# A change to a kernel

A Trainium2 kernel in raw Bass. Each change is traced through the code before it is run; then its result is given, and at the end why.

## The inputs

From the reference program:

~~~python
kernel_name = 'mk_vit_tower_d1_tok_img768_r4_48a25b'
~~~

The reference program's inputs, by name, type and shape:

~~~text
x: float32 [64, 3, 96, 96]
L0_tok_conv_w: float32 [192, 3, 16, 16]
L0_tok_conv_b: float32 [192]
L0_tok_pos_table: float32 [1024, 192]
L0_attn_Wq: float32 [192, 192]
L0_attn_Wk: float32 [192, 192]
L0_attn_bk: float32 [192]
L0_attn_Wv: float32 [192, 192]
L0_attn_bv: float32 [192]
L0_attn_gq: float32 [192]
L0_attn_gk: float32 [192]
L0_attn_Wo: float32 [192, 192]
L0_attn_bo: float32 [192]
L0_ffn_Ws: float32 [192, 9]
L0_ffn_bs: float32 [9]
L0_ffn_W1: float32 [9, 192, 768]
L0_ffn_b1: float32 [9, 768]
L0_ffn_W2: float32 [9, 768, 192]
L0_ffn_b2: float32 [9, 192]
~~~

## The kernel

This version passes the check below. Parts that the changes do not touch are left out, as marked.

~~~python
from contextlib import ExitStack
import concourse.bass as bass
from concourse import mybir
F32 = mybir.dt.float32
I32 = mybir.dt.int32
ALU = mybir.AluOpType
ACT = mybir.ActivationFunctionType
AX = mybir.AxisListType
P = 128
IMAGES, CHANNELS, SIDE = 64, 3, 96
PATCH = 16
GRID = SIDE // PATCH
SEQ = GRID * GRID
TOKENS = IMAGES * SEQ
TILES = TOKENS // P
D = 192
DB = D - P
PIXELS = CHANNELS * PATCH * PATCH
KC = PIXELS // P
HEADS, HD = 12, 16
HEADS_A = P // HD
PAIRS = HEADS // 2
DFF = 768
FC = DFF // P
FH = DFF // 2
EXPERTS = 9
EPS = 1e-5
GROUPS = (TOKENS + EXPERTS * (P - 1)) // P
AHEAD = 8
ROW = D + 2
# ... lines 31 to 36 stand in the diff
POS_TABLE_SIDE = 32
CONSTS = {}
_at = 0
for _name, _n in (("ident", P), ("before", P), ("ones", P), ("first", EXPERTS), ("thresholds", TILES),
                  ("groups", GROUPS), ("keep", TE), ("heads_a", HEADS_A), ("heads_b", HEADS - HEADS_A),
                  ("parity", 2)):
    CONSTS[_name] = (_at, _at + _n)
    _at += _n
NCONST = _at
def tile_at(i, k):
    return 2 * i + k, k % 2, i + k // 2
def vit_kernel(nc, patches, conv_w, conv_b, pos, w_qkv, w_o, gq, gk, w_router, w1, w1_rest, w2, b2, consts, ids, out):
    packed = nc.dram_tensor("packed_tokens", (GROUPS * P, ROW), F32, kind="Internal").ap()
    v_dram = nc.dram_tensor("v_rows", (TOKENS, D), F32, kind="Internal").ap()
    v_by_image = v_dram.rearrange("(n k) d -> k n d", k=SEQ)
    with ExitStack() as ctx:
# ... lines 53 to 56 left out
        bank = [ctx.enter_context(nc.psum_tensor(f"bank{i}", [P, 512], F32)) for i in range(8)]
# ... lines 58 to 60 left out
        B2 = sb("B2", EXPERTS * D)
        H = sb("H", TILES * D)
        QK = sb("QK", 4 * TOKENS)
# ... lines 64 to 66 left out
        NEGHALF = sb("NEGHALF", 2)
# ... lines 68 to 75 left out
        def const(name, rows=P):
            a, b = CONSTS[name]
            return CST[0:rows, a:b]
# ... lines 79 to 85 left out
        PT = [cut(KC * P) for _ in range(2)]
        CW = cut(KC * D)
        WQKV = [cut(3 * D) for _ in range(2)]
        XN = [cut(D) for _ in range(2)]
        QKN = [cut(2 * D) for _ in range(2)]
        VST = [cut(D) for _ in range(2)]
        marks[0] = 0
        HT = [cut(DFF) for _ in range(2)]
# ... lines 94 to 103 left out
        KR = ring(0, nk)
        SB = ring(2 * nk, ns)
        PR = ring(2 * (nk + ns), ns)
        W1R = ring(0, 2 * DFF)
        XTF = ring(4 * DFF, 2 * P)
        XT = [sb(f"XT{i}", 2 * P) for i in range(2)]
        V2 = [sb(f"V2{i}", STEP_IMAGES * D) for i in range(2)]
        VS = [sb(f"VS{i}", STEP_IMAGES * D) for i in range(2)]
        NP2 = STEP_IMAGES * PAIRS
        MX = sb("MX", NP2)
        SM = sb("SM", NP2)
        RC = sb("RC", NP2)
        R2 = sb("R2", 2 * NP2)
        GAIN = sb("GAIN", 4)
        GM = sb("GM", HEADS)
        STH = sb("STH", 6)
        STQK = sb("STQK", 12)
        MVH = [sb(f"MVH{i}", 2) for i in range(2)]
        MVQK = [sb(f"MVQK{i}", 4) for i in range(2)]
        RSH = [sb(f"RSH{i}", 1) for i in range(2)]
        RSQK = [sb(f"RSQK{i}", 2) for i in range(2)]
        VE = sb("VE", 3)
# ... lines 126 to 129 left out
        QA, QB = QK[:, 0:TOKENS], QK[:, TOKENS:2 * TOKENS]
# ... lines 131 to 133 left out
        consts_in = sem("consts_in")
        pos_in = [sem(f"pos_in{i}") for i in range(2)]
        gains_in = sem("gains_in")
        patch_w_in = sem("patch_w_in")
        mixer_w_in = sem("mixer_w_in")
        expert_w_in = sem("expert_w_in")
        patch_in = [sem(f"patch_in{i}") for i in range(2)]
        gains_ready = sem("gains_ready")
        set_up = sem("set_up")
        h_set = sem("h_set")
        conv_done = sem("conv_done")
        h_added = sem("h_added")
        h_stats = sem("h_stats")
        h_aggr = sem("h_aggr")
        h_rstd = sem("h_rstd")
        xn_ready = sem("xn_ready")
        h_plus_xn = sem("h_plus_xn")
        xt_transposed = sem("xt_transposed")
        xt_copied = sem("xt_copied")
        qk_done = sem("qk_done")
        v_done = sem("v_done")
        v_copied = sem("v_copied")
        v_stored = [sem(f"v_stored{i}") for i in range(2)]
        qk_stats = sem("qk_stats")
        qk_aggr = sem("qk_aggr")
        qk_rstd = sem("qk_rstd")
        qk_normed = sem("qk_normed")
        qkT_done = sem("qkT_done")
        qkT_copied = sem("qkT_copied")
        waited = sem("waited")
        ve_h = sem("ve_h")
        ve_qk = sem("ve_qk")
        kr_ready = sem("kr_ready")
        scores_done = sem("scores_done")
        max_ready = sem("max_ready")
        s_shifted = sem("s_shifted")
        exp_done = sem("exp_done")
        denom = sem("denom")
        v2_in = [sem(f"v2_in{i}") for i in range(2)]
        vs_ready = sem("vs_ready")
        pv_done = sem("pv_done")
        o_copied = sem("o_copied")
# ... lines 176 to 203 left out
        packed_zeroed = sem("packed_zeroed")
# ... lines 205 to 208 left out
        id_ready = sem("id_ready")
        y_biased = sem("y_biased")
        y_scaled = sem("y_scaled")
        y_added = [sem(f"y_added{i}") for i in range(2)]
        base_ready = sem("base_ready")
        out_stored = [sem(f"out_stored{i}") for i in range(4)]
# ... lines 215 to 231 stand in the diff
        def _(sp):
            def h_rows(t0, t1):
                return slice(t0 * D, t1 * D)
            sp.dma_start(PT[0], patches[0]).then_inc(patch_in[0], 16)
            sp.dma_start(CW, conv_w).then_inc(patch_w_in, 16)
            sp.dma_start(PT[1], patches[1]).then_inc(patch_in[1], 16)
            sp.dma_start(CB[:], conv_b).then_inc(pos_in[0], 16)
            sp.dma_start(H[:, h_rows(0, FIRST_ROWS)], pos[:, h_rows(0, FIRST_ROWS)]).then_inc(pos_in[0], 16)
            sp.dma_start(CST[:], consts).then_inc(consts_in, 16)
            sp.dma_start(WQKV[0], w_qkv[0:P]).then_inc(patch_w_in, 16)
            sp.dma_start(WQKV[1][0:DB + 1], w_qkv[P:D + 1]).then_inc(patch_w_in, 16)
            def load_patch(t, par):
                sp.wait_ge(conv_done, t - 1)
                sp.dma_start(PT[par], patches[bass.ds(t, 1)].rearrange("a p n -> (a p) n")).then_inc(patch_in[par], 16)
            def store_v(t, par):
                sp.wait_ge(v_copied, t + 1)
                sp.dma_start(v_dram[bass.ds(t * P, P)], VST[par]).then_inc(v_stored[par], 16)
            def load_up(e):
                cols = bass.ds(e * DFF, DFF)
                sp.dma_start(W1A[:, cols], w1[:, cols]).then_inc(expert_w_in, 16)
                sp.dma_start(W1B[0:DB + 1, cols], w1_rest[:, cols]).then_inc(expert_w_in, 16)
# ... lines 253 to 295 stand in the diff
            for r in range(2):
                sp.dma_start(XF[r], packed[r * P:r * P + P]).then_inc(xr_in[r], 16)
            sp.dma_start(SLOT_ROWS[:, :].rearrange("p (g w) -> p g w", w=2),
                         packed.rearrange("(g p) w -> p g w", p=P)[:, :, D:ROW]).then_inc(slot_rows_in, 16)
            for t in range(TILES):
                sp.wait_ge(base_ready, t + 1)
                sp.dma_start(out[t * P:t * P + P], BASE[t % 4]).then_inc(out_stored[t % 4], 16)
            with sp.Fori(0, (GROUPS - 2) // 2) as i:
                for u in range(2):
                    sp.wait_ge(ffn_t_done, TILES + 2 * i + u + 1)
                    sp.dma_start(XF[u], packed[bass.ds((2 * i + u + 2) * P, P)]).then_inc(xr_in[u], 16)
            for ring4 in range(4):
                sp.wait_ge(out_stored[ring4], 16 * len(range(ring4, TILES, 4)))
            for par in range(2):
                sp.wait_ge(y_added[par], 16 * GROUPS // 2)
        @block.tensor
        def _(pe):
            ident = const("ident")
# ... lines 314 to 323 stand in the diff
                pe.transpose(dst[:, 0:P], src[:, 0:P], ident)
                return pe.transpose(dst[0:DB, P:2 * P], src[:, P:D], ident)
# ... lines 326 to 369 stand in the diff
                for n in range(STEP_IMAGES):
                    for j in range(PAIRS):
                        if j < HEADS_A // 2:
                            at = n * HEADS_A * SEQ + j * K2
                            keys, queries = ka[:, at:at + K2], QA[:, bass.ds(a * STEP_TOKENS + n * SEQ, SEQ)]
                        else:
# ... lines 376 to 385 stand in the diff
                    for j in range(PAIRS):
# ... lines 387 to 403 stand in the diff
                if k >= 1:
                    pe.wait_ge(h2_added, t)
                o = OR[par]
                pe.matmul(bank[0][:, 0:D], o[:, 0:P], WO[:, 0:D], start=True, stop=False)
                pe.matmul(bank[0][:, 0:D], o[0:DB + 1, P:2 * P], WO[0:DB + 1, D:2 * D], start=False, stop=True).then_inc(w_done, 1)
            def ffn_transpose(n, par, guard):
                if guard:
                    pe.wait_ge(ffn_xt, n)
                transpose_tile(XF[par], bank[4]).then_inc(ffn_t_done, 1)
            def ffn_up(n, par, first, rest, guard):
                pe.wait_ge(ffn_xt, n + 1)
                x = XTF[par]
                for c in range(FC):
                    g, at = c // (FC // 2), c % (FC // 2) * P
                    if guard and at == 0:
                        pe.wait_ge(gelu_done, 2 * n - 1 + g)
                    pe.matmul(bank[2 + g][:, at:at + P], first[:, c * P:c * P + P], x[:, 0:P], start=True, stop=False)
                    last = pe.matmul(bank[2 + g][:, at:at + P], rest[0:DB + 1, c * P:c * P + P], x[0:DB + 1, P:2 * P],
# ... lines 422 to 424 left out
            def ffn_down(n, par, expert, guard):
                if guard:
                    pe.wait_ge(y_used, n - 1)
                for c in range(FC):
                    if c % (FC // 2) == 0:
                        pe.wait_ge(gelu_done, 2 * n + 1 + c // (FC // 2))
                    last = pe.matmul(bank[5 + par][:, 0:D], HT[par][:, c * P:c * P + P], W2[:, bass.ds((expert * FC + c) * D, D)],
# ... lines 432 to 440 left out
            def mixer_step(i, ks):
                kw, k1, kr, kt, kf, kh = ks
# ... lines 443 to 476 left out
            def group_step(i, ks):
                kt, kf, kh = ks
# ... lines 479 to 486 left out
                if kh is not None:
                    n, par, half = tile_at(i, kh)
                    expert = pe.value_load(GROUP_EXPERT[0:1, bass.ds(n, 1)], min_val=0, max_val=EXPERTS - 1)
                    ffn_down(TILES + n, par, expert, True)
            pe.wait_ge(groups_ready, 1)
            two_by_two(pe, group_step, (0, 1, 2), GROUPS)
        @block.scalar
        def _(act):
# ... lines 495 to 540 stand in the diff
                    if guard and g == 0:
                        act.wait_ge(y_done, n - 1)
                    act.activation(HT[par][:, g * FH:g * FH + FH], bank[2 + g][:, 0:FH], ACT.Gelu).then_inc(gelu_done, 1)
            def copy_xf(n, par, guard):
                act.wait_ge(ffn_t_done, n + 1)
                if guard:
                    act.wait_ge(f1_done, 2 * (n - 1))
                copy_xt(XTF[par], bank[4]).then_inc(ffn_xt, 1)
            def mixer_step(i, ks):
                ko, kx, kt, kg = ks
                if ko is not None:
                    t, par, half = tile_at(i, ko)
                    if ko >= 2:
                        act.wait_ge(w_done, t - 1)
                    act.activation(OR[par][:, 0:P], QA[:, bass.ds(t * P, P)], ACT.Copy)
                    act.activation(OR[par][0:DB, P:2 * P], QB[0:DB, bass.ds(t * P, P)], ACT.Copy).then_inc(or_ready, 1)
# ... lines 557 to 568 left out
            def exp_logits(s):
                if s == TILES + 1:
                    act.wait_ge(log_shifted, 1)
                    act.activation(RT[:, 3 * TE:4 * TE], RT[:, 2 * TE:3 * TE], ACT.Exp).then_inc(log_exp, 1)
            act.wait_ge(o_copied, STEPS + 2)
            act.wait_ge(set_up, 6)
            two_by_two(act, mixer_step, (0, 1, AHEAD, AHEAD + 1), TILES, exp_logits)
            def group_step(i, ks):
                kx, kg = ks
# ... lines 578 to 580 left out
                if kx is not None:
                    n, par, half = tile_at(i, kx)
                    copy_xf(TILES + n, par, True)
            two_by_two(act, group_step, (0, 1), GROUPS)
        @block.vector
        def _(dve):
            def norm(dst, src, mv, rstd):
                return dve.tensor_scalar(dst, src, mv[:, 0:1], rstd, ALU.subtract, ALU.mult)
            for par in range(2):
                dve.memset(XT[par][DB:DB + 1, P:2 * P], 1.0).then_inc(set_up, 1)
            dve.wait_ge(consts_in, 16)
            dve.wait_ge(gains_in, 64)
            dve.tensor_scalar(GM[:, 0:HEADS_A], const("heads_a"), GAIN[:, 0:1], GAIN[:, 1:2], ALU.mult, ALU.mult)
# ... lines 594 to 601 stand in the diff
                    if kn >= 2:
                        dve.wait_ge(xt_transposed, t - 1)
                        dve.wait_ge(h_plus_xn, t - 1)
                    norm(XN[par], H[:, bass.ds(t * D, D)], MVH[par], RSH[par][:, 0:1]).then_inc(xn_ready, 1)
                if kq is not None:
# ... lines 607 to 676 stand in the diff
                    t, par, half = tile_at(i, kn)
                    dve.wait_ge(h2_rstd, t + 1)
                    if kn >= 2:
                        dve.wait_ge(xt1_done, t - 1)
                        dve.wait_ge(xn2_saved, t - 1)
                    norm(XR[par], H[:, bass.ds(t * D, D)], MVH[par], RSH[par][:, 0:1]).then_inc(xn2_ready, 1)
                if kl is not None:
                    t, par, half = tile_at(i, kl)
                    dve.wait_ge(router_done, t + 1)
                    dve.tensor_copy(LOG[:, bass.ds(t * EXPERTS, EXPERTS)], bank[7][:, 0:EXPERTS]).then_inc(log_copied, 1)
                if kw is not None:
                    t, par, half = tile_at(i, kw)
                    dve.wait_ge(w_done, t + 1)
                    h = H[:, bass.ds(t * D, D)]
                    dve.tensor_tensor(h, bank[0][:, 0:D], h, ALU.add).then_inc(h2_added, 1)
                    dve.wait_ge(h2_added, t + 1)
                    ride(dve)
                    dve.bn_stats(STH[:, :], h).then_inc(h2_stats, 1)
# ... lines 695 to 724 left out
            counts, running, before = te(4), te(5), te(6)
# ... lines 726 to 730 left out
                then(dve.tensor_tensor(by_tile(scratch), by_tile(scratch), over_t(const("first")), ALU.mult))
                then(dve.reduce_max(pick, by_tile(scratch), axis=AX.X))
                dve.tensor_tensor(by_tile(onehot), over_t(const("first")), over_e(pick), ALU.is_equal).then_inc(chosen, 1)
# ... lines 734 to 801 left out
            def group_step(i, ks):
                kw, kh = ks
# ... lines 804 to 806 left out
                if kh is not None:
# ... lines 808 to 814 left out
                    dve.tensor_scalar(YR[par], YR[par], SLOT_ROWS[:, bass.ds(n * 2, 1)], None, ALU.mult).then_inc(y_scaled, 1)
# ... lines 816 to 824 left out
        def _(pool):
            pool.memset(NEGHALF[:, :], -0.5).then_inc(zeroed, 1)
            pool.memset(SB[0][:, 0:D + 1], 0.0).then_inc(zeroed, 1)
            pool.memset(SB[0][:, D + 1:ROW].bitcast(I32), TOKENS).then_inc(zeroed, 1)
            def add_bias(t0, t1):
                h = H[:, t0 * D:t1 * D].rearrange("p (t d) -> p t d", d=D)
                pool.tensor_tensor(h, h, CB[:, :].unsqueeze(1).to_broadcast([P, t1 - t0, D]), ALU.add).then_inc(h_set, 1)
            pool.wait_ge(pos_in[0], 32)
            add_bias(0, FIRST_ROWS)
# ... lines 834 to 877 stand in the diff
                    pool.tensor_tensor(KR[par][:, n * width:(n + 1) * width].rearrange("p (h q) -> p h q", q=SEQ),
                                       KA[:, bass.ds(a * STEP_TOKENS + n * SEQ, SEQ)].unsqueeze(1).to_broadcast([P, HEADS_A, SEQ]),
                                       GM[:, 0:HEADS_A].unsqueeze(2).to_broadcast([P, HEADS_A, SEQ]), ALU.mult)
                base, hb = STEP_IMAGES * width, HEADS - HEADS_A
                for n in range(STEP_IMAGES):
                    last = pool.tensor_tensor(KR[par][0:DB, base + n * hb * SEQ:base + (n + 1) * hb * SEQ].rearrange("p (h q) -> p h q", q=SEQ),
# ... lines 884 to 894 stand in the diff
                    t, par, half = tile_at(i, kh)
                    if kh >= 1:
                        pool.wait_ge(h2_rstd, t)
                    pool.wait_ge(h2_aggr, t + 1)
                    ride(pool)
                    pool.tensor_scalar(VE[:, 0:1], MVH[par][:, 1:2], EPS, None, ALU.add).then_inc(ve_h, 1)
                    pool.wait_ge(ve_h, TILES + t + 1)
                    pool.tensor_tensor(RSH[par][:, :], VE[:, 0:1], NEGHALF[:, 0:1], ALU.pow).then_inc(h2_rstd, 1)
                if kx is not None:
                    t, par, half = tile_at(i, kx)
                    pool.wait_ge(xn2_ready, t + 1)
                    pool.tensor_copy(XN2[:, bass.ds(t * ROW, D)], XR[par]).then_inc(xn2_saved, 1)
                if kf is not None:
# ... lines 908 to 911 left out
                    pool.tensor_copy(XF[par][:, 0:D], XN2[:, bass.ds(t * ROW, D)]).then_inc(xf_copied, 1)
# ... lines 913 to 918 left out
            def group_step(i, ks):
                kh, = ks
# ... lines 921 to 940 left out
def _consts(np):
# ... lines 942 to 952 left out
    row = np.arange(P)[:, None]
# ... lines 954 to 957 left out
def _position_rows(np):
    edges = np.arange(1.0 / POS_TABLE_SIDE, 1.0, 1.0 / POS_TABLE_SIDE, dtype=np.float32)
    at = np.searchsorted(edges, np.arange(0.0, 1.0 - 1e-06, 1.0 / GRID, dtype=np.float32), side="right")
# ... lines 961 to 973 left out
    pos = g["L0_tok_pos_table"][_position_rows(np)]
    pos = np.tile(pos, (IMAGES, 1)).reshape(TILES, P, D).transpose(1, 0, 2).reshape(P, TILES * D)
# ... lines 976 to 989 left out
        "b2": np.tile(g["L0_ffn_b2"].reshape(1, -1), (P, 1)),
# ... lines 991 to 1000 left out
~~~

## The check

Each version is built for the chip and then run in the instruction-level simulator with its race detector on. The run must end, and the outputs must be finite and agree with the reference within bounds. A version can fail by a data race, a semaphore race, a deadlock, NaN or inf, wrong values, a read of memory that it has not written, or a refusal by the build. The simulator fills memory that was never written with NaN and refuses most reads of bytes that still belong to an earlier tile.

## Change 1, to the kernel above

~~~diff
--- before.py
+++ after.py
@@ -31,6 +31,8 @@
 STEP_IMAGES = 2
 FIRST_ROWS = 3
 STEPS = IMAGES // STEP_IMAGES
+PAIR_STEPS = STEPS // 2
+SPREAD_LAG, SCORE_LAG, WEIGH_LAG = 6, 7, 8
 STEP_TOKENS = STEP_IMAGES * SEQ
 K2 = 2 * SEQ
 TE = TILES * EXPERTS
@@ -215,17 +217,21 @@
         block = ctx.enter_context(nc.Block())
         def ride(e):
             e.sem_inc(waited, 1)
-        def two_by_two(e, step, lags, tiles, after=None):
+        def two_by_two(e, step, lags, tiles, after=None, counts=None):
+            counts = counts or [tiles] * len(lags)
             last = max(lags)
+            end = max(lag + count for lag, count in zip(lags, counts))
             first = last + 2 + (tiles - last) % 2
+            assert first < tiles <= min(lag + count for lag, count in zip(lags, counts))
+            def alone(s):
+                step(0, [s - lag if 0 <= s - lag < count else None for lag, count in zip(lags, counts)])
             for s in range(first):
-                step(0, [s - lag if s >= lag else None for lag in lags])
-            assert first < tiles
+                alone(s)
             with e.Fori(0, (tiles - first) // 2) as i:
                 for u in range(2):
                     step(i, [first + u - lag for lag in lags])
-            for s in range(tiles, tiles + last):
-                step(0, [s - lag if 0 <= s - lag < tiles else None for lag in lags])
+            for s in range(tiles, end):
+                alone(s)
                 if after:
                     after(s)
         @block.sync
@@ -253,43 +259,40 @@
             def load_down(e):
                 cols = bass.ds(e * FC * D, FC * D)
                 sp.dma_start(W2[:, cols], w2[:, cols]).then_inc(expert_w_in, 16)
-            for t in range(2, 4):
-                load_patch(t, t % 2)
-            sp.dma_start(H[:, h_rows(FIRST_ROWS, TILES)], pos[:, h_rows(FIRST_ROWS, TILES)]).then_inc(pos_in[1], 16)
-            for row, g in enumerate((gq, gk)):
-                sp.dma_start(GAIN[:, row:row + 1], g[0:P]).then_inc(gains_in, 16)
-                sp.dma_start(GAIN[0:DB, 2 + row:3 + row], g[P:D]).then_inc(gains_in, 16)
-            with sp.Fori(0, (TILES - 4) // 2) as i:
-                for u in range(2):
-                    load_patch(2 * i + 4 + u, u)
-                    store_v(2 * i + u, u)
-                load_up(i)
-            for t in range(TILES - 4, TILES):
-                store_v(t, t % 2)
+            def v2_load(p, i, k):
+                sp.wait_ge(v_stored[0], 16 * (i + (k + 2) // 2 + 1))
+                sp.wait_ge(v_stored[1], 16 * (i + (k + 1) // 2 + 1))
+                for par in range(2):
+                    a = 2 * p + par
+                    if k >= 1:
+                        sp.wait_ge(vs_ready, a - 1)
+                    for copy in range(2):
+                        sp.dma_start(V2[par][copy * SEQ:copy * SEQ + SEQ, :].rearrange("p (n d) -> p n d", n=STEP_IMAGES),
+                                     v_by_image[:, bass.ds(a * STEP_IMAGES, STEP_IMAGES), :]).then_inc(v2_in[par], 16)
+            def load_step(i, ks):
+                kp, kv, k2, ke = ks
+                if kp == 4:
+                    sp.dma_start(H[:, h_rows(FIRST_ROWS, TILES)], pos[:, h_rows(FIRST_ROWS, TILES)]).then_inc(pos_in[1], 16)
+                    for row, g in enumerate((gq, gk)):
+                        sp.dma_start(GAIN[:, row:row + 1], g[0:P]).then_inc(gains_in, 16)
+                        sp.dma_start(GAIN[0:DB, 2 + row:3 + row], g[P:D]).then_inc(gains_in, 16)
+                if kp is not None and kp >= 2:
+                    t, par, half = tile_at(i, kp)
+                    load_patch(t, par)
+                if kv is not None:
+                    t, par, half = tile_at(i, kv)
+                    store_v(t, par)
+                if k2 is not None:
+                    v2_load(tile_at(i, k2)[0], i, k2)
+                if ke is not None:
+                    load_up(tile_at(i, ke)[0])
+                    load_down(tile_at(i, ke)[0])
+            two_by_two(sp, load_step, (0, 4, SPREAD_LAG + 2, TILES - EXPERTS), TILES,
+                       counts=(TILES, TILES, PAIR_STEPS, EXPERTS))
+            sp.dma_start(B2[:], b2).then_inc(expert_w_in, 16)
             for dst, src in ((WO[:, 0:D], w_o[0:P]), (WO[0:DB + 1, D:2 * D], w_o[P:D + 1]),
                              (WR[:, 0:EXPERTS], w_router[0:P]), (WR[0:DB + 1, EXPERTS:2 * EXPERTS], w_router[P:D + 1])):
                 sp.dma_start(dst, src).then_inc(mixer_w_in, 16)
-            for par in range(2):
-                sp.wait_ge(v_stored[par], 16 * TILES // 2)
-            def v2_load(a, par):
-                for copy in range(2):
-                    sp.dma_start(V2[par][copy * SEQ:copy * SEQ + SEQ, :].rearrange("p (n d) -> p n d", n=STEP_IMAGES),
-                                 v_by_image[:, bass.ds(a * STEP_IMAGES, STEP_IMAGES), :]).then_inc(v2_in[par], 16)
-            for a in range(2):
-                v2_load(a, a)
-            for e in range((TILES - 4) // 2, EXPERTS):
-                load_up(e)
-            sp.dma_start(B2[:], b2).then_inc(expert_w_in, 16)
-            def v2_next(i):
-                for u in range(2):
-                    a = 2 * i + 2 + u
-                    sp.wait_ge(vs_ready, a - 1)
-                    v2_load(a, u)
-            with sp.Fori(0, EXPERTS) as i:
-                v2_next(i)
-                load_down(i)
-            with sp.Fori(EXPERTS, (STEPS - 2) // 2) as i:
-                v2_next(i)
             sp.dma_start(IDS[:], ids).then_inc(mixer_w_in, 16)
             sp.wait_ge(scattered, 16 * TILES)
             sp.wait_ge(ffn_t_done, TILES)
@@ -314,10 +317,10 @@
             def conv(i, k):
                 t, par, half = tile_at(i, k)
                 pe.wait_ge(patch_in[par], 16 * (half + 1))
-                if k >= 2:
-                    pe.wait_ge(h_added, t - 1)
+                if k >= 1:
+                    pe.wait_ge(h_added, t)
                 for c in range(KC):
-                    last = pe.matmul(bank[par][:, 0:D], PT[par][:, c * P:c * P + P], CW[:, c * D:c * D + D],
+                    last = pe.matmul(bank[0][:, 0:D], PT[par][:, c * P:c * P + P], CW[:, c * D:c * D + D],
                                      start=c == 0, stop=c == KC - 1)
                 last.then_inc(conv_done, 1)
             def transpose_tile(src, dst):
@@ -326,44 +329,35 @@
             def transpose_xn(i, k):
                 t, par, half = tile_at(i, k)
                 pe.wait_ge(xn_ready, t + 1)
-                if k >= 1:
-                    pe.wait_ge(xt_copied, t)
-                transpose_tile(XN[par], bank[2]).then_inc(xt_transposed, 1)
+                if k >= 3:
+                    pe.wait_ge(qkT_copied, t - 2)
+                transpose_tile(XN[par], bank[1]).then_inc(xt_transposed, 1)
             def project(i, k):
                 t, par, half = tile_at(i, k)
                 pe.wait_ge(xt_copied, t + 1)
-                if k >= 2:
-                    pe.wait_ge(qk_normed, t - 1)
+                if k >= 1:
+                    pe.wait_ge(qk_normed, t)
                 x = XT[par]
-                pe.matmul(bank[3 + par][:, 0:2 * D], x[:, 0:P], WQKV[0][:, 0:2 * D], start=True, stop=False)
-                pe.matmul(bank[3 + par][:, 0:2 * D], x[0:DB + 1, P:2 * P], WQKV[1][0:DB + 1, 0:2 * D], start=False, stop=True).then_inc(qk_done, 1)
+                pe.matmul(bank[2][:, 0:2 * D], x[:, 0:P], WQKV[0][:, 0:2 * D], start=True, stop=False)
+                pe.matmul(bank[2][:, 0:2 * D], x[0:DB + 1, P:2 * P], WQKV[1][0:DB + 1, 0:2 * D], start=False, stop=True).then_inc(qk_done, 1)
                 if k >= 1:
                     pe.wait_ge(v_copied, t)
-                pe.matmul(bank[5][:, 0:D], x[:, 0:P], WQKV[0][:, 2 * D:3 * D], start=True, stop=False)
-                pe.matmul(bank[5][:, 0:D], x[0:DB + 1, P:2 * P], WQKV[1][0:DB + 1, 2 * D:3 * D], start=False, stop=True).then_inc(v_done, 1)
+                pe.matmul(bank[3][:, 0:D], x[:, 0:P], WQKV[0][:, 2 * D:3 * D], start=True, stop=False)
+                pe.matmul(bank[3][:, 0:D], x[0:DB + 1, P:2 * P], WQKV[1][0:DB + 1, 2 * D:3 * D], start=False, stop=True).then_inc(v_done, 1)
             def transpose_qk(i, k):
                 t, par, half = tile_at(i, k)
                 pe.wait_ge(qk_normed, t + 1)
-                pe.wait_ge(qkT_copied, t + 1)
+                pe.wait_ge(xt_copied, min(t + 3, TILES) if isinstance(t, int) else t + 3)
                 n = QKN[par]
                 for j in range(2):
-                    pe.transpose(bank[6][:, j * P:j * P + P], n[:, j * D:j * D + P], ident)
+                    pe.transpose(bank[1][:, j * P:j * P + P], n[:, j * D:j * D + P], ident)
                 for j in range(2):
-                    last = pe.transpose(bank[6][0:DB, (2 + j) * P:(3 + j) * P], n[:, j * D + P:j * D + D], ident)
+                    last = pe.transpose(bank[1][0:DB, (2 + j) * P:(3 + j) * P], n[:, j * D + P:j * D + D], ident)
                 last.then_inc(qkT_done, 1)
-            def patch_step(i, ks):
-                for stage, k in zip((conv, transpose_qk, project, transpose_xn), ks):
-                    if k is not None:
-                        stage(i, k)
-            pe.sem_inc(qkT_done, 2)
-            pe.wait_ge(consts_in, 16)
-            pe.wait_ge(patch_w_in, 48)
-            pe.wait_ge(set_up, 2)
-            two_by_two(pe, patch_step, (0, 4, 2, 1), TILES)
-            def scores(i, k):
-                a, par, half = tile_at(i, k)
+            def scores(p, par, k):
+                a = 2 * p + par
                 pe.wait_ge(kr_ready, a + 1)
-                if k >= 2:
+                if k >= 1:
                     pe.wait_ge(s_shifted, a - 1)
                 ka = KR[par][:, 0:STEP_IMAGES * HEADS_A * SEQ]
                 kb = KR[par][0:DB, STEP_IMAGES * HEADS_A * SEQ:]
@@ -376,10 +370,10 @@
                             at = n * (HEADS - HEADS_A) * SEQ + (j - HEADS_A // 2) * K2
                             keys, queries = kb[:, at:at + K2], QB[0:DB, bass.ds(a * STEP_TOKENS + n * SEQ, SEQ)]
                         o = (n * PAIRS + j) * SEQ
-                        last = pe.matmul(bank[par][0:K2, o:o + SEQ], keys, queries, start=True, stop=True)
+                        last = pe.matmul(bank[4 + par][0:K2, o:o + SEQ], keys, queries, start=True, stop=True)
                 last.then_inc(scores_done, 1)
-            def weigh_v(i, k):
-                a, par, half = tile_at(i, k)
+            def weigh_v(p, par):
+                a = 2 * p + par
                 pe.wait_ge(vs_ready, a + 1)
                 pe.wait_ge(o_copied, a + 1)
                 for n in range(STEP_IMAGES):
@@ -387,17 +381,33 @@
                         at = n * PAIRS + j
                         row = 32 * (j % 4)
                         col = (j // 4) * STEP_TOKENS + n * SEQ
-                        last = pe.matmul(bank[2 + par][row:row + 32, col:col + SEQ], VS[par][0:K2, at * 32:at * 32 + 32],
+                        last = pe.matmul(bank[6 + par][row:row + 32, col:col + SEQ], VS[par][0:K2, at * 32:at * 32 + 32],
                                          PR[par][0:K2, at * SEQ:at * SEQ + SEQ], start=True, stop=True)
                 last.then_inc(pv_done, 1)
-            def attention_step(i, ks):
-                for stage, k in zip((scores, weigh_v), ks):
-                    if k is not None:
-                        stage(i, k)
-            pe.wait_ge(qkT_copied, TILES + 1)
-            pe.wait_ge(v_copied, TILES)
-            pe.wait_ge(h_added, TILES)
-            two_by_two(pe, attention_step, (0, 2), STEPS)
+            def patch_step(i, ks):
+                kc, kq, kp, kx, k_scores, k_weigh = ks
+                if k_scores is not None:
+                    scores(tile_at(i, k_scores)[0], 0, k_scores)
+                if kc is not None:
+                    conv(i, kc)
+                if k_weigh is not None:
+                    weigh_v(tile_at(i, k_weigh)[0], 0)
+                if kq is not None:
+                    transpose_qk(i, kq)
+                if k_scores is not None:
+                    scores(tile_at(i, k_scores)[0], 1, k_scores)
+                if kp is not None:
+                    project(i, kp)
+                if k_weigh is not None:
+                    weigh_v(tile_at(i, k_weigh)[0], 1)
+                if kx is not None:
+                    transpose_xn(i, kx)
+            pe.sem_inc(qkT_done, 2)
+            pe.wait_ge(consts_in, 16)
+            pe.wait_ge(patch_w_in, 48)
+            pe.wait_ge(set_up, 2)
+            two_by_two(pe, patch_step, (0, 4, 2, 1, SCORE_LAG, WEIGH_LAG), TILES,
+                       counts=(TILES,) * 4 + (PAIR_STEPS,) * 2)
             def project_o(i, k):
                 t, par, half = tile_at(i, k)
                 pe.wait_ge(or_ready, t + 1)
@@ -495,46 +505,51 @@
             def copy_xt(dst, src):
                 act.activation(dst[:, 0:P], src[:, 0:P], ACT.Copy)
                 return act.activation(dst[0:DB, P:2 * P], src[0:DB, P:2 * P], ACT.Copy)
+            def exp_scores(p, par, k):
+                a = 2 * p + par
+                act.wait_ge(s_shifted, a + 1)
+                if k >= 1:
+                    act.wait_ge(pv_done, a - 1)
+                act.activation(PR[par][0:K2, :], SB[par][0:K2, :], ACT.Exp, scale=HD ** -0.5).then_inc(exp_done, 1)
+            def copy_o(p, par):
+                a = 2 * p + par
+                act.wait_ge(pv_done, a + 1)
+                act.activation(QA[:, bass.ds(a * STEP_TOKENS, STEP_TOKENS)], bank[6 + par][:, 0:STEP_TOKENS], ACT.Copy)
+                act.activation(QB[0:DB, bass.ds(a * STEP_TOKENS, STEP_TOKENS)],
+                               bank[6 + par][0:DB, STEP_TOKENS:2 * STEP_TOKENS], ACT.Copy).then_inc(o_copied, 1)
             def patch_step(i, ks):
-                kx, kv, kq = ks
+                kx, kv, kq, k_exp, k_o = ks
+                if k_exp is not None:
+                    exp_scores(tile_at(i, k_exp)[0], 0, k_exp)
+                if k_o is not None:
+                    copy_o(tile_at(i, k_o)[0], 0)
+                if kq is not None:
+                    t, par, half = tile_at(i, kq)
+                    act.wait_ge(qkT_done, t + 3)
+                    qk = QK[:, :].rearrange("p (j g n) -> p j g n", j=2, g=2)
+                    act.activation(qk[:, :, 0, bass.ds(t * P, P)],
+                                   bank[1][:, 0:2 * P].rearrange("p (j n) -> p j n", j=2), ACT.Copy)
+                    act.activation(qk[0:DB, :, 1, bass.ds(t * P, P)],
+                                   bank[1][0:DB, 2 * P:4 * P].rearrange("p (j n) -> p j n", j=2), ACT.Copy).then_inc(qkT_copied, 1)
+                if k_exp is not None:
+                    exp_scores(tile_at(i, k_exp)[0], 1, k_exp)
+                if kv is not None:
+                    t, par, half = tile_at(i, kv)
+                    act.wait_ge(v_done, t + 1)
+                    if kv >= 2:
+                        act.wait_ge(v_stored[par], 16 * half)
+                    act.activation(VST[par], bank[3][:, 0:D], ACT.Copy).then_inc(v_copied, 1)
+                if k_o is not None:
+                    copy_o(tile_at(i, k_o)[0], 1)
                 if kx is not None:
                     t, par, half = tile_at(i, kx)
                     act.wait_ge(xt_transposed, t + 1)
                     if kx >= 2:
                         act.wait_ge(v_done, t - 1)
-                    copy_xt(XT[par], bank[2]).then_inc(xt_copied, 1)
-                if kv is not None:
-                    t, par, half = tile_at(i, kv)
-                    act.wait_ge(v_done, t + 1)
-                    if kv >= 2:
-                        act.wait_ge(v_stored[par], 16 * half)
-                    act.activation(VST[par], bank[5][:, 0:D], ACT.Copy).then_inc(v_copied, 1)
-                if kq is not None:
-                    t, par, half = tile_at(i, kq)
-                    act.wait_ge(qkT_done, t + 3)
-                    qk = QK[:, :].rearrange("p (j g n) -> p j g n", j=2, g=2)
-                    act.activation(qk[:, :, 0, bass.ds(t * P, P)],
-                                   bank[6][:, 0:2 * P].rearrange("p (j n) -> p j n", j=2), ACT.Copy)
-                    act.activation(qk[0:DB, :, 1, bass.ds(t * P, P)],
-                                   bank[6][0:DB, 2 * P:4 * P].rearrange("p (j n) -> p j n", j=2), ACT.Copy).then_inc(qkT_copied, 1)
-            act.sem_inc(qkT_copied, 1)
+                    copy_xt(XT[par], bank[1]).then_inc(xt_copied, 1)
             act.sem_inc(o_copied, 2)
-            two_by_two(act, patch_step, (1, 2, 4), TILES)
-            def attention_step(i, ks):
-                ke, ko = ks
-                if ke is not None:
-                    a, par, half = tile_at(i, ke)
-                    act.wait_ge(s_shifted, a + 1)
-                    if ke >= 2:
-                        act.wait_ge(pv_done, a - 1)
-                    act.activation(PR[par][0:K2, :], SB[par][0:K2, :], ACT.Exp, scale=HD ** -0.5).then_inc(exp_done, 1)
-                if ko is not None:
-                    a, par, half = tile_at(i, ko)
-                    act.wait_ge(pv_done, a + 1)
-                    act.activation(QA[:, bass.ds(a * STEP_TOKENS, STEP_TOKENS)], bank[2 + par][:, 0:STEP_TOKENS], ACT.Copy)
-                    act.activation(QB[0:DB, bass.ds(a * STEP_TOKENS, STEP_TOKENS)],
-                                   bank[2 + par][0:DB, STEP_TOKENS:2 * STEP_TOKENS], ACT.Copy).then_inc(o_copied, 1)
-            two_by_two(act, attention_step, (0, 2), STEPS)
+            two_by_two(act, patch_step, (1, 2, 4, SCORE_LAG, WEIGH_LAG), TILES,
+                       counts=(TILES,) * 3 + (PAIR_STEPS,) * 2)
             def gelu(n, par, guard):
                 for g in range(2):
                     act.wait_ge(f1_done, 2 * n + 1 + g)
@@ -594,8 +609,36 @@
             dve.tensor_scalar(GM[0:DB, HEADS_A:HEADS], const("heads_b", DB), GAIN[0:DB, 2:3], GAIN[0:DB, 3:4],
                               ALU.mult, ALU.mult).then_inc(gains_ready, 1)
             dve.wait_ge(h_set, 1)
+            def attention_step(i, m, k_max, d, k_share):
+                if k_share is not None:
+                    p = tile_at(i, k_share)[0]
+                    a = 2 * p + d
+                    dve.wait_ge(exp_done, a + 1)
+                    dve.reduce_sum(SM[0:K2, :], PR[d][0:K2, :].rearrange("p (m q) -> p m q", q=SEQ), axis=AX.X).then_inc(denom, 1)
+                if k_max is not None:
+                    b = 2 * tile_at(i, k_max)[0] + m
+                    dve.wait_ge(scores_done, b + 1)
+                    dve.reduce_max(MX[0:K2, :], bank[4 + m][0:K2, 0:NP2 * SEQ].rearrange("p (m q) -> p m q", q=SEQ), axis=AX.X).then_inc(max_ready, 1)
+                if k_share is not None:
+                    dve.wait_ge(denom, 3 * a + 1)
+                    dve.reciprocal(RC[0:K2, :], SM[0:K2, :]).then_inc(denom, 1)
+                if k_max is not None:
+                    dve.wait_ge(max_ready, b + 1)
+                    dve.tensor_tensor(SB[m][0:K2, :].rearrange("p (m q) -> p m q", q=SEQ),
+                                      bank[4 + m][0:K2, 0:NP2 * SEQ].rearrange("p (m q) -> p m q", q=SEQ),
+                                      MX[0:K2, :].unsqueeze(2).to_broadcast([K2, NP2, SEQ]), ALU.subtract).then_inc(s_shifted, 1)
+                if k_share is not None:
+                    dve.wait_ge(denom, 3 * a + 2)
+                    dve.tensor_tensor(R2[0:K2, :].rearrange("p (m h) -> p m h", h=2),
+                                      RC[0:K2, :].unsqueeze(2).to_broadcast([K2, NP2, 2]),
+                                      const("parity", K2).unsqueeze(1).to_broadcast([K2, NP2, 2]), ALU.mult).then_inc(denom, 1)
+                    dve.wait_ge(denom, 3 * a + 3)
+                    dve.wait_ge(v2_in[d], 32 * (p + 1))
+                    dve.tensor_tensor(VS[d][0:K2, :].rearrange("p (m d) -> p m d", d=HD),
+                                      V2[d][0:K2, :].rearrange("p (m d) -> p m d", d=HD),
+                                      R2[0:K2, :].unsqueeze(2).to_broadcast([K2, 2 * NP2, HD]), ALU.mult).then_inc(vs_ready, 1)
             def patch_step(i, ks):
-                kh, kn, ks_, kq = ks
+                kh, kn, ks_, kq, k_max, k_share = ks
                 if kn is not None:
                     t, par, half = tile_at(i, kn)
                     dve.wait_ge(h_rstd, t + 1)
@@ -607,70 +650,36 @@
                     t, par, half = tile_at(i, kq)
                     dve.wait_ge(qk_rstd, t + 1)
                     dve.wait_ge(qkT_done, t + 1)
-                    norm(QKN[par][:, 0:D], bank[3 + par][:, 0:D], MVQK[par][:, 0:2], RSQK[par][:, 0:1])
-                    norm(QKN[par][:, D:2 * D], bank[3 + par][:, D:2 * D], MVQK[par][:, 2:4], RSQK[par][:, 1:2]).then_inc(qk_normed, 1)
+                    norm(QKN[par][:, 0:D], bank[2][:, 0:D], MVQK[par][:, 0:2], RSQK[par][:, 0:1])
+                    norm(QKN[par][:, D:2 * D], bank[2][:, D:2 * D], MVQK[par][:, 2:4], RSQK[par][:, 1:2]).then_inc(qk_normed, 1)
+                attention_step(i, 0, k_max, 1, k_share)
                 if kh is not None:
                     t, par, half = tile_at(i, kh)
                     if kh == FIRST_ROWS:
                         dve.wait_ge(h_set, 2)
                     dve.wait_ge(conv_done, t + 1)
                     h = H[:, bass.ds(t * D, D)]
-                    dve.tensor_tensor(h, bank[par][:, 0:D], h, ALU.add).then_inc(h_added, 1)
+                    dve.tensor_tensor(h, bank[0][:, 0:D], h, ALU.add).then_inc(h_added, 1)
+                    dve.wait_ge(h_added, t + 1)
+                    ride(dve)
+                    dve.bn_stats(STH[:, :], H[:, bass.ds(t * D, D)]).then_inc(h_stats, 1)
+                    dve.wait_ge(h_stats, t + 1)
+                    ride(dve)
+                    dve.bn_aggr(MVH[par][:, :], STH[:, :]).then_inc(h_aggr, 1)
+                attention_step(i, 1, k_max, 0, k_max)
                 if ks_ is not None:
                     t, par, half = tile_at(i, ks_)
                     dve.wait_ge(qk_done, t + 1)
                     for j in range(2):
-                        last = dve.bn_stats(STQK[:, 6 * j:6 * j + 6], bank[3 + par][:, j * D:j * D + D])
+                        last = dve.bn_stats(STQK[:, 6 * j:6 * j + 6], bank[2][:, j * D:j * D + D])
                     last.then_inc(qk_stats, 1)
-                if kh is not None:
-                    t, par, half = tile_at(i, kh)
-                    dve.wait_ge(h_added, t + 1)
-                    ride(dve)
-                    dve.bn_stats(STH[:, :], H[:, bass.ds(t * D, D)]).then_inc(h_stats, 1)
-                if ks_ is not None:
-                    t, par, half = tile_at(i, ks_)
                     dve.wait_ge(qk_stats, t + 1)
                     ride(dve)
                     for j in range(2):
                         last = dve.bn_aggr(MVQK[par][:, 2 * j:2 * j + 2], STQK[:, 6 * j:6 * j + 6])
                     last.then_inc(qk_aggr, 1)
-                if kh is not None:
-                    t, par, half = tile_at(i, kh)
-                    dve.wait_ge(h_stats, t + 1)
-                    ride(dve)
-                    dve.bn_aggr(MVH[par][:, :], STH[:, :]).then_inc(h_aggr, 1)
-            two_by_two(dve, patch_step, (0, 1, 2, 4), TILES)
-            def attention_step(i, ks):
-                km, kd = ks
-                if kd is not None:
-                    a, par, half = tile_at(i, kd)
-                    dve.wait_ge(exp_done, a + 1)
-                    dve.reduce_sum(SM[0:K2, :], PR[par][0:K2, :].rearrange("p (m q) -> p m q", q=SEQ), axis=AX.X).then_inc(denom, 1)
-                if km is not None:
-                    a, par, half = tile_at(i, km)
-                    dve.wait_ge(scores_done, a + 1)
-                    dve.reduce_max(MX[0:K2, :], bank[par][0:K2, 0:NP2 * SEQ].rearrange("p (m q) -> p m q", q=SEQ), axis=AX.X).then_inc(max_ready, 1)
-                if kd is not None:
-                    dve.wait_ge(denom, 3 * tile_at(i, kd)[0] + 1)
-                    dve.reciprocal(RC[0:K2, :], SM[0:K2, :]).then_inc(denom, 1)
-                if km is not None:
-                    a, par, half = tile_at(i, km)
-                    dve.wait_ge(max_ready, a + 1)
-                    dve.tensor_tensor(SB[par][0:K2, :].rearrange("p (m q) -> p m q", q=SEQ),
-                                      bank[par][0:K2, 0:NP2 * SEQ].rearrange("p (m q) -> p m q", q=SEQ),
-                                      MX[0:K2, :].unsqueeze(2).to_broadcast([K2, NP2, SEQ]), ALU.subtract).then_inc(s_shifted, 1)
-                if kd is not None:
-                    a, par, half = tile_at(i, kd)
-                    dve.wait_ge(denom, 3 * a + 2)
-                    dve.tensor_tensor(R2[0:K2, :].rearrange("p (m h) -> p m h", h=2),
-                                      RC[0:K2, :].unsqueeze(2).to_broadcast([K2, NP2, 2]),
-                                      const("parity", K2).unsqueeze(1).to_broadcast([K2, NP2, 2]), ALU.mult).then_inc(denom, 1)
-                    dve.wait_ge(denom, 3 * a + 3)
-                    dve.wait_ge(v2_in[par], 32 * (half + 1))
-                    dve.tensor_tensor(VS[par][0:K2, :].rearrange("p (m d) -> p m d", d=HD),
-                                      V2[par][0:K2, :].rearrange("p (m d) -> p m d", d=HD),
-                                      R2[0:K2, :].unsqueeze(2).to_broadcast([K2, 2 * NP2, HD]), ALU.mult).then_inc(vs_ready, 1)
-            two_by_two(dve, attention_step, (0, 1), STEPS)
+            two_by_two(dve, patch_step, (0, 1, 2, 3, SCORE_LAG, WEIGH_LAG), TILES,
+                       counts=(TILES,) * 4 + (PAIR_STEPS,) * 2)
             def mixer_step(i, ks):
                 kw, kn, kl, kh = ks
                 if kn is not None:
@@ -834,44 +843,9 @@
             pool.wait_ge(zeroed, 3)
             pool.dma_start(packed.rearrange("(g p) d -> p g d", p=P),
                            SB[0][:, 0:ROW].unsqueeze(1).to_broadcast([P, GROUPS, ROW])).then_inc(packed_zeroed, 16)
-            def patch_step(i, ks):
-                kh, kq, kx = ks
-                if kh == 1:
-                    pool.wait_ge(pos_in[1], 16)
-                    add_bias(FIRST_ROWS, TILES)
-                if kh is not None:
-                    t, par, half = tile_at(i, kh)
-                    if kh >= 1:
-                        pool.wait_ge(h_rstd, t)
-                    pool.wait_ge(h_aggr, t + 1)
-                    ride(pool)
-                    pool.tensor_scalar(VE[:, 0:1], MVH[par][:, 1:2], EPS, None, ALU.add).then_inc(ve_h, 1)
-                if kq is not None:
-                    t, par, half = tile_at(i, kq)
-                    if kq >= 1:
-                        pool.wait_ge(qk_rstd, t)
-                    pool.wait_ge(qk_aggr, t + 1)
-                    ride(pool)
-                    pool.tensor_scalar(VE[:, 1:3], MVQK[par].rearrange("p (j s) -> p j s", s=2)[:, :, 1], EPS, None, ALU.add).then_inc(ve_qk, 1)
-                if kh is not None:
-                    t, par, half = tile_at(i, kh)
-                    pool.wait_ge(ve_h, t + 1)
-                    pool.tensor_tensor(RSH[par][:, :], VE[:, 0:1], NEGHALF[:, 0:1], ALU.pow).then_inc(h_rstd, 1)
-                if kq is not None:
-                    t, par, half = tile_at(i, kq)
-                    pool.wait_ge(ve_qk, t + 1)
-                    pool.tensor_tensor(RSQK[par][:, :], VE[:, 1:3], NEGHALF[:, 0:2], ALU.pow).then_inc(qk_rstd, 1)
-                if kx is not None:
-                    t, par, half = tile_at(i, kx)
-                    pool.wait_ge(xn_ready, t + 1)
-                    h = H[:, bass.ds(t * D, D)]
-                    pool.tensor_tensor(h, h, XN[par], ALU.add).then_inc(h_plus_xn, 1)
-            two_by_two(pool, patch_step, (0, 2, 1), TILES)
-            pool.wait_ge(gains_ready, 1)
-            pool.wait_ge(qkT_copied, TILES + 1)
-            pool.wait_ge(packed_zeroed, 16)
-            def spread(a, par, guard):
-                if guard:
+            def spread(p, par, k):
+                a = 2 * p + par
+                if k >= 1:
                     pool.wait_ge(scores_done, a - 1)
                 width = HEADS_A * SEQ
                 for n in range(STEP_IMAGES):
@@ -884,11 +858,43 @@
                                               KB[0:DB, bass.ds(a * STEP_TOKENS + n * SEQ, SEQ)].unsqueeze(1).to_broadcast([DB, hb, SEQ]),
                                               GM[0:DB, HEADS_A:HEADS].unsqueeze(2).to_broadcast([DB, hb, SEQ]), ALU.mult)
                 last.then_inc(kr_ready, 1)
-            for a in range(2):
-                spread(a, a, False)
-            with pool.Fori(0, (STEPS - 2) // 2) as i:
-                for u in range(2):
-                    spread(2 * i + 2 + u, u, True)
+            def patch_step(i, ks):
+                kh, kq, kx, k_spread = ks
+                if kh == 1:
+                    pool.wait_ge(pos_in[1], 16)
+                    add_bias(FIRST_ROWS, TILES)
+                if kx is not None:
+                    t, par, half = tile_at(i, kx)
+                    pool.wait_ge(xn_ready, t + 1)
+                    h = H[:, bass.ds(t * D, D)]
+                    pool.tensor_tensor(h, h, XN[par], ALU.add).then_inc(h_plus_xn, 1)
+                if kh is not None:
+                    t, par, half = tile_at(i, kh)
+                    if kh >= 1:
+                        pool.wait_ge(h_rstd, t)
+                    pool.wait_ge(h_aggr, t + 1)
+                    ride(pool)
+                    pool.tensor_scalar(VE[:, 0:1], MVH[par][:, 1:2], EPS, None, ALU.add).then_inc(ve_h, 1)
+                    pool.wait_ge(ve_h, t + 1)
+                    pool.tensor_tensor(RSH[par][:, :], VE[:, 0:1], NEGHALF[:, 0:1], ALU.pow).then_inc(h_rstd, 1)
+                if k_spread is not None:
+                    p = tile_at(i, k_spread)[0]
+                    if k_spread == 0:
+                        pool.wait_ge(gains_ready, 1)
+                        pool.wait_ge(packed_zeroed, 16)
+                    pool.wait_ge(qkT_copied, p + 3)
+                    for par in range(2):
+                        spread(p, par, k_spread)
+                if kq is not None:
+                    t, par, half = tile_at(i, kq)
+                    if kq >= 1:
+                        pool.wait_ge(qk_rstd, t)
+                    pool.wait_ge(qk_aggr, t + 1)
+                    ride(pool)
+                    pool.tensor_scalar(VE[:, 1:3], MVQK[par].rearrange("p (j s) -> p j s", s=2)[:, :, 1], EPS, None, ALU.add).then_inc(ve_qk, 1)
+                    pool.wait_ge(ve_qk, t + 1)
+                    pool.tensor_tensor(RSQK[par][:, :], VE[:, 1:3], NEGHALF[:, 0:2], ALU.pow).then_inc(qk_rstd, 1)
+            two_by_two(pool, patch_step, (0, 2, 1, SPREAD_LAG), TILES, counts=(TILES,) * 3 + (PAIR_STEPS,))
             def mixer_step(i, ks):
                 kh, kx, kf = ks
                 if kh is not None:
~~~

### Trace

1. Hunks in order.
 - Constants: PAIR_STEPS = 32 // 2 = 16; lags 6, 7, 8.
 - `two_by_two`: per-stage `counts`, an assert, `alone`, a new tail end.
 - SP: patch loads, v stores, V2 loads and expert weights merge into `load_step`; the H and GAIN DMAs move under `if kp == 4`; semaphores pos_in, gains_in, v_stored, v2_in, expert_w_in.
 - PE `conv`: bank[par] becomes bank[0], with the wait `if k >= 1: h_added, t`.
 - PE other stages: both transposes use bank[1], projections banks 2 and 3, scores banks 4 and 5, weighing banks 6 and 7; one merged `patch_step`.
 - ACT: exp and copy_o merge in; `act.sem_inc(qkT_copied, 1)` goes.
 - DVE: attention interleaves in two calls; the qk norm moves from lag 4 to lag 3.
 - Pool: spread merges in at lag 6.

2. Loop arithmetic. TOKENS = 2304 and TILES = 18. PE and DVE have last = 8, first = 8+2+0 = 10, four trips (s = 10..17) and end = max(22, 24) = 24. SP has last = 9, first = 9+2+1 = 12, three trips, end 24, with expert loads at s = 9..17 giving e = 0..8. Pool has last = 6, first = 8, five trips, end 22. The assert holds: min(lag+count) is 18 on SP, PE, DVE and Pool, and 19 on ACT. The mixer calls without counts give first = 12 on PE, ACT and DVE and 10 on Pool, all < 18. No stage loses or repeats a tile.

3. Bank 1 is shared by two transposes; can one overwrite an uncopied result? xn(1) comes after `project(0)` in PE step 2, which waits xt_copied >= 1; xn(2) likewise after xt_copied >= 2. qk(0) at s = 4 waits xt_copied >= 3. xn(3) waits qkT_copied >= 1. A middle trip, s = 12: qk(8) waits xt_copied >= 11, covering xn(10), and xn(11) waits qkT_copied >= 9, covering qk(8).
 The tail is harder: qk(16) at s = 20 follows qk(15), and its own wait on ACT's copies is only xt_copied >= 18. However, PE step 20 opens with `scores(13, 0)`, which waits kr_ready >= 27, and `spread(13)` waits `qkT_copied, p + 3` = 16. So tile 15 has been copied. qk(17) is covered the same way by scores(14).

4. Do the tiles that a pair needs exist at spread? Pair p ends at token 144p+143. For p = 15 that is token 2303, tile 17, needing 18 copies, and p + 3 = 18. For p = 0, two copies are needed and three are awaited. Enough throughout.

5. DVE's second call passes `k_max` as the share index with d = 0. Is that a typo? At step s it shares (s-7, 0), and the next step's first call shares (s-8+1, 1), so a runs 0, 1, 2, ... and the `denom` values 3a+1..3a+3 stay in order. SB[0] for p is written after the previous step waited exp_done for (p-1, 0). VS[d] is protected because exp of a waits pv_done >= a-1. These orders hold.

6. The start-up waits need a run by hand, since `conv` gained a stricter wait. The old text was `if k >= 2: pe.wait_ge(h_added, t - 1)`, so conv(0) and conv(1) needed no DVE work. The new text is `if k >= 1: pe.wait_ge(h_added, t)`, so conv(1) waits h_added >= 1. Only the DVE line `dve.tensor_tensor(h, bank[0][:, 0:D], h, ALU.add).then_inc(h_added, 1)` raises it.

7. What does DVE do before its first h_added? Its program runs memsets, `dve.wait_ge(consts_in, 16)`, `dve.wait_ge(gains_in, 64)`, the GM products, `dve.wait_ge(h_set, 1)`, and only then `two_by_two(dve, patch_step, ...)`. So h_added stays 0 until gains_in reaches 64, which takes all four GAIN DMAs at 16 each.

8. Who issues those four DMAs? SP, inside `load_step`, under `if kp == 4`. The SP opening list has patches 0 and 1, CW, CB, the first H rows, CST and the two WQKV parts, and no gains. SP trips:
 - s = 0 and s = 1: kp is 0 and 1; no patch load, and kv, k2, ke are None.
 - s = 2: `load_patch(2)` waits conv_done >= 1. conv(0) has no h_added wait, so this passes.
 - s = 3: `load_patch(3)` waits conv_done >= 2, which needs conv(1).
 - s = 4: H and GAIN DMAs, reached only after s = 3.

9. Does the chain close into a cycle? SP at s = 3 waits for conv(1). PE at step 1, with no score or weigh stage active (their lags are 7 and 8), waits h_added >= 1 in conv(1). DVE waits gains_in >= 64. The gains are behind SP's s = 3 wait. Values stand at conv_done = 1, h_added = 0, gains_in = 0. Each engine waits in its own program order, so no later line can rescue it.

10. Can another source break it? The old code issued the gains from SP after load_patch(2) and load_patch(3), needing conv_done >= 2 as well, but conv(1) then had bank[1] and no h_added wait, so the cycle did not exist. The diff removes that issue and adds only the `kp == 4` one. h_added has no seed increment: `pe.sem_inc(qkT_done, 2)` and `act.sem_inc(o_copied, 2)` raise other semaphores. Pool can finish its first add_bias (pos_in[0] = 32), giving h_set = 1, but DVE has not reached that wait. The cycle stands.

11. Remaining places, briefly. In steady state Pool's step s waits qkT_copied >= s-3, served by PE and ACT in step s before anything needing that spread, so no second cycle appears. V2 loads: k = 0 waits v_stored[0] >= 32 and v_stored[1] >= 16, covering tiles 0..2, enough for pair 0; k = 15 waits both at 144, all nine stores per parity. Where W2 lies in SBUF is left out, so its earlier load cannot be judged here.

12. Weighing: the merged pipeline's bank and buffer orders hold on the printed lines, but the start-up does not. SP, PE and DVE wait in a ring on every schedule, before the first tile is added to H. The forecast is a hang at the beginning of the patch phase, with conv_done at 1 and gains_in at 0.

Verdict before the run: it deadlocks (chance of passing: 3 in 100).

### Result

The version deadlocked.

~~~text
DeadlockException: Deadlock detected!
simulate(): machine quiescent with 41 timeline(s) still parked — deadlock:
  core 0 I-2627: parked on SemWait { wait: SyncWait { sync_type: semaphore, id: 119, ant_name: Some("xt_transposed"), wait_mode: sem_ge_imm, wait_value: Some(1), wait_reg: None }, receive_overhead_ns: 8 }
  core 0 I-3359: parked on SemWait { wait: SyncWait { sync_type: semaphore, id: 103, ant_name: Some("gains_in"), wait_mode: sem_ge_imm, wait_value: Some(64), wait_reg: None }, receive_overhead_ns: 7 }
  core 0 I-450: parked on SemWait { wait: SyncWait { sync_type: semaphore, id: 113, ant_name: Some("h_added"), wait_mode: sem_ge_imm, wait_value: Some(1), wait_reg: None }, receive_overhead_ns: 29 }
[cut]
~~~

## Trying a fix

Steps 6 to 10 found this ring: I-3359 is DVE's `gains_in` wait for 64, I-450 is PE's `h_added` wait for 1 in conv(1). SP's `conv_done` wait is not in the cut message. The gains must be issued ahead of `load_patch(3)`.

~~~diff
--- before.py
+++ after.py
@@ -272,5 +272,5 @@
             def load_step(i, ks):
                 kp, kv, k2, ke = ks
-                if kp == 4:
+                if kp == 3:
                     sp.dma_start(H[:, h_rows(FIRST_ROWS, TILES)], pos[:, h_rows(FIRST_ROWS, TILES)]).then_inc(pos_in[1], 16)
                     for row, g in enumerate((gq, gk)):
~~~

At kp == 3 the DMAs of H and GAIN precede `load_patch(3)`, and the only conv wait before them is `conv_done` >= 1, which conv(0) meets, having no `h_added` wait. DVE can then reach `h_added`. The DMA count stays four, so `gains_in` still ends at 64, and both destinations are first written there. The remaining risk is a second fault hidden behind the start-up, likely in the left-out placement of W2; the printed bank and buffer orders hold. Chance of passing: 86 in 100.

The patched version passed the check.

The run bears out that issuing the gains before `load_patch(3)` opens the ring, and no further fault showed in this check; the patched version was not run on a chip. The patch cures the fault. It gives up only placement: the H load moves one SP step earlier too, which the fault did not require. SP's opening list would also do for the gains. The forecast's "likely in the left-out placement of W2" was a guess at left-out lines.

## Why change 1 failed

Rule, from the code: each engine runs its stream in program order, so a wait holds back every later line of that engine, including a DMA that another engine needs.

The original kernel also put the gains behind `load_patch(3)`. There `conv(1)` had its own bank and no `h_added` wait.

A chip would be harmed too: the Trainium skill's page on debugging hangs names unsatisfiable semaphore waits as a cause of hangs.

The trace in hindsight. Step 9 decided it; steps 6 to 8 supply the values. One clause of step 6 is too strong, that `conv(0)` and `conv(1)` "needed no DVE work": before `conv(0)`, PE already runs `pe.wait_ge(set_up, 2)`, which DVE's two memsets raise. Those memsets stand ahead of the gains wait, so the ring is unaffected. In step 2 the 22 in `max(22, 24)` is PE's alone: DVE's tile stages have lags up to 3 and end at 21, so its end is still 24. The recount agrees: first = 10, 12 and 8 on PE, SP and Pool; four gains at 16 make 64; `spread(13)` waits 16 copies; the last V2 load waits 144 on both parities. Step 11 left W2's placement open, as those lines are left out. The patched version keeps that load order, so the check accepts it, which settles nothing about a chip. The bank 1 sharing of step 3 and the interleaving of step 5 also stand unchanged there.

To carry over. When a wait is added or made stricter, as when a double-buffered PSUM bank becomes single, list what the awaited engine must receive before it can make the awaited increment, and check that nothing on that list is issued only after a wait that needs the newly delayed instruction.
